# A change to a kernel

A Trainium2 kernel in raw Bass for eight cores. Each change is traced through the code before it is run; then its result is given, and at the end why.

## The inputs

The reference program's inputs, by name, type and shape, before any split over the cores:

~~~text
L0_attn_x: float32 [8, 2048, 1024]
L0_attn_Wq: float32 [1024, 1024]
L0_attn_Wk: float32 [1024, 1024]
L0_attn_Wv: float32 [1024, 1024]
L0_attn_Wo: float32 [1024, 1024]
L0_attn_gamma: float32 [1024]
L0_attn_beta: float32 [1024]
L0_attn_Wg1: float32 [1024, 64]
L0_attn_Wg2: float32 [64, 1024]
L0_ffn_W: float32 [1024, 1024]
L0_ffn_b: float32 [1024]
L0_ffn_lora_down: float32 [4, 100]
L0_ffn_lora_up: float32 [50, 4]
L0_ffn_down_aux: float32 [100, 1024]
L0_ffn_up_aux: float32 [1024, 50]
~~~

## The kernel

This version passes the check below. Parts that the changes do not touch are left out, as marked.

~~~python
import numpy as np
import ml_dtypes
import concourse.bass as bass
import concourse.mybir as mybir
from concourse.bass_utils import run_bass_kernel_spmd
F32 = mybir.dt.float32
BF16 = mybir.dt.bfloat16
I32 = mybir.dt.int32
AF = mybir.ActivationFunctionType
ALU = mybir.AluOpType
T = 2048
E = 1024
H = 16
DH = 64
CH = 128
NCH = T // CH
NPAIR = H // 2
NTILE = T // 128
TB = 256
NB = T // TB
EPS = 1e-5
NRING = 8
WQ, WK, WV, WF, WO = range(5)
BF = np.dtype(ml_dtypes.bfloat16)
def A(ten, row0, col0, dims, rowcount=None):
    stride = ten.shape[1]
    if rowcount is None:
        rowcount = ten.shape[0] - row0
    return bass.AP(ten, row0 * stride + col0, [[stride, rowcount]] + list(dims))
def _build_slopes(n):
    def po2(m):
        start = 2.0 ** (-(2.0 ** (-(np.log2(m) - 3))))
        return [start * start ** i for i in range(m)]
    if np.log2(n).is_integer():
        return po2(n)
    closest = 2 ** int(np.floor(np.log2(n)))
    return po2(closest) + _build_slopes(2 * closest)[0::2][: n - closest]
# ... lines 38 to 64 left out
        maskt=maskt.astype(BF), lamqb=lamqb.astype(BF), lamkb=lamkb.astype(BF),
        lamcb=lamcb.astype(BF), identb=np.eye(128, dtype=BF))
def block_steps(b, fill):
    g, h, t = 2 * b, 2 * b + 1, 2 * b + 4
    n = len(fill)
    at = {i: [] for i in range(-1, n)}
    after_o = max(fill.index(("O", b - 1, 3)), 7)
    after_f = fill.index(("F", b, 3)) if ("F", b, 3) in fill else 0
    at[-1] += ([("t1", b)] if b >= 2 else []) + [("s", g, 0)]
    at[0] += [("s", g, 1), ("kt", g)]
    if b == 1:
        at[1] += [("nt", 1)]
        at[3] += [("gd", b, 0)]
        at[4] += [("gd", b, 1)]
    else:
        at[1] += [("gd", b, 0)]
        at[3] += [("gd", b, 1)]
    at[2] += [("qkv", g), ("sv", g), ("kvm", g), ("ost", g), ("kvd", g + 1)]
    if b == 1:
        at[2] += [("y", 1)]
        at[4] += [("xst", 6), ("xst", 7)]
        at[5] += [("xn", 6), ("xn", 7)]
    at[5] += [("no", g)]
    at[after_o] += [("nt", g), ("s", h, 0)]
    at[after_o + 1] += [("s", h, 1), ("kt", h), ("y", g)]
    at[after_o + 2] += [("qkv", h), ("sv", h), ("kvm", h), ("ost", h), ("kvd", h + 1)]
    last = min(max(after_o + 5, 13), n - 3)
    if t < NTILE:
        at[max(after_f + 1, 9)] += [("xt", t)]
        at[max(after_f + 2, 12)] += [("xt", t + 1)]
    at[last] += [("no", h)]
    if t + 2 < NTILE:
        at[last] += [("xst", t + 2), ("xst", t + 3)]
        at[last + 1] += [("xn", t + 2), ("xn", t + 3)]
    at[last + 1] += [("nt", h), ("qh", g + 2), ("qh", h + 2)]
    at[min(last + 3, n - 1)] += [("y", h)]
    s = list(at[-1])
    for i, u in enumerate(fill):
        s.append(u)
        s += at[i]
    return s
def four(kind, b):
    return [(kind, b, u) for u in range(4)]
def make_steps():
    s = [("ld", WQ, 0), ("ld", WQ, 1), ("xst", 0), ("ld", WQ, 2), ("xst", 1), ("xn", 0), ("xt", 0),
         ("ld", WQ, 3), ("xn", 1), ("xt", 1)]
    s += [("st", WQ, 0, 0), ("st", WQ, 1, 0), ("xst", 2), ("ld", WQ, 4), ("xn", 2),
          ("st", WQ, 2, 0), ("xst", 3), ("ld", WQ, 5), ("xt", 2), ("st", WQ, 3, 0), ("xn", 3),
          ("st", WQ, 4, 0), ("xt", 3), ("ld", WQ, 6), ("ld", WQ, 7), ("small",)]
    s += [("ld", w, k) for w in (WK, WF, WV) for k in range(8)]
    s += [("st", WQ, 5, 0), ("st", WQ, 0, 1), ("st", WQ, 1, 1), ("st", WQ, 2, 1), ("st", WQ, 6, 0),
          ("st", WQ, 3, 1), ("st", WQ, 4, 1), ("st", WQ, 7, 0), ("st", WQ, 5, 1), ("st", WQ, 6, 1),
          ("st", WQ, 7, 1)]
    s += [("st", WK, 0, 0), ("st", WK, 1, 0), ("lp",), ("st", WK, 2, 0), ("lu", 0), ("lu", 1),
          ("st", WK, 3, 0), ("t1", 0), ("st", WK, 4, 0), ("t1", 1), ("st", WK, 5, 0), ("gd", 0, 0),
          ("st", WK, 6, 0), ("gd", 0, 1), ("st", WK, 7, 0)]
    for u in range(4):
        s += [("K", 1, u), ("st", WF, 2 * u, 0), ("st", WF, 2 * u + 1, 0)]
    for u in range(2):
        s += [("F", 1, u)] + [("st", WV, 4 * u + k, 0) for k in range(4)]
    s += [("ld", WO, k) for k in range(6)] + [("qh", 0), ("kvd", 0), ("qh", 1), ("ld", WO, 6),
                                              ("ld", WO, 7)]
    s += [("s", 0, 0), ("V", 1, 0), ("s", 0, 1), ("kt", 0), ("V", 1, 1), ("qkv", 0),
          ("sv", 0), ("kvm", 0), ("ost", 0), ("kvd", 1), ("V", 1, 2), ("s", 1, 0), ("F", 1, 2),
          ("xst", 4), ("xst", 5), ("V", 1, 3), ("s", 1, 1), ("kt", 1), ("F", 1, 3), ("no", 0),
          ("xn", 4), ("xn", 5), ("nt", 0), ("xt", 4), ("qkv", 1), ("sv", 1), ("kvm", 1), ("ost", 1),
          ("kvd", 2), ("qh", 2), ("qh", 3), ("xt", 5), ("y", 0), ("no", 1)]
    s += block_steps(1, four("Q", 2) + four("K", 2) + four("O", 0) + four("V", 2))
    for b in range(2, NB - 2):
        s += block_steps(b, four("O", b - 1) + four("F", b) + four("Q", b + 1) + four("K", b + 1)
                         + four("V", b + 1))
    b = NB - 2
    s += block_steps(b, four("O", b - 1) + four("Q", b + 1) + four("K", b + 1) + four("V", b + 1))
    b = NB - 1
    g, h = 2 * b, 2 * b + 1
    s += [("t1", b), ("s", g, 0), ("F", b - 1, 0), ("s", g, 1), ("kt", g), ("F", b - 1, 1),
          ("gd", b, 0), ("qkv", g), ("sv", g), ("kvm", g), ("ost", g), ("F", b - 1, 2), ("gd", b, 1),
          ("s", h, 0), ("F", b - 1, 3), ("s", h, 1), ("O", b - 1, 0), ("no", g), ("O", b - 1, 1),
          ("qkv", h), ("sv", h), ("ost", h), ("O", b - 1, 2), ("nt", g), ("O", b - 1, 3), ("F", b, 0),
          ("y", g), ("no", h), ("F", b, 1), ("F", b, 2), ("nt", h), ("F", b, 3), ("y", h),
          ("OL", 0, 0), ("OL", 0, 1), ("OL", 1, 0), ("OL", 1, 1)]
    return s
def build():
    nc = bass.Bass("TRN2", target_bir_lowering=False)
    dx = nc.dram_tensor("x", [T, E], F32, kind="ExternalInput").ap()
    dxt = nc.dram_tensor("xt", [NB * 128, 2048], F32, kind="ExternalInput").ap()
    dws = [nc.dram_tensor(n, [E, E], F32, kind="ExternalInput").ap()
           for n in ("wq", "wk", "wv", "wt", "wo")]
    dwg1 = nc.dram_tensor("wg1", [128, 512], F32, kind="ExternalInput").ap()
    dwg2 = nc.dram_tensor("wg2", [128, 512], F32, kind="ExternalInput").ap()
    dcol = nc.dram_tensor("cols", [128, 24], F32, kind="ExternalInput").ap()
    dldown = nc.dram_tensor("ldownt", [100, 4], F32, kind="ExternalInput").ap()
    dlup = nc.dram_tensor("lup", [50, 4], F32, kind="ExternalInput").ap()
    ddaux = nc.dram_tensor("daux", [100, E], F32, kind="ExternalInput").ap()
    duaux = nc.dram_tensor("uauxt", [50, E], F32, kind="ExternalInput").ap()
    dmaskt = nc.dram_tensor("maskt", [128, H * CH], BF16, kind="ExternalInput").ap()
    dlamqb = nc.dram_tensor("lamqb", [128, 1024], BF16, kind="ExternalInput").ap()
    dlamkb = nc.dram_tensor("lamkb", [128, 1024], BF16, kind="ExternalInput").ap()
    dlamcb = nc.dram_tensor("lamcb", [128, 512], BF16, kind="ExternalInput").ap()
    didb = nc.dram_tensor("identb", [128, 128], BF16, kind="ExternalInput").ap()
    dy = nc.dram_tensor("y", [NB * 128, 2048], F32, kind="ExternalOutput").ap()
    cur = 16768
    off = {}
    def mk(name, shape, dt, at=None):
        nonlocal cur
        size = shape[1] * (2 if dt == BF16 else 4)
        if at is None:
            cur = (cur + 63) // 64 * 64
            at = cur
            cur += size
        off[name] = at
        return nc.alloc_sbuf_tensor_at(name, shape, dt, offset=at)
    WS = [mk(n, [128, 8192], BF16) for n in ("WQ", "WK", "WV", "WF", "WO")]
    WG1 = mk("WG1", [128, 1024], BF16)
    WG2 = mk("WG2", [128, 512], BF16)
    RING = [mk(f"RING{i}", [128, 1024], F32) for i in range(NRING)]
    XN = [mk(f"XN{i}", [128, 1024], BF16) for i in range(2)]
    XNT = [mk(f"XNT{i}", [128, 2048], BF16) for i in range(2)]
    QT = [mk(f"QT{i}", [128, 2048], BF16) for i in range(2)]
    KT = [mk(f"KT{i}", [128, 2048], BF16) for i in range(2)]
    VO = [mk(f"VO{i}", [128, 2048], BF16) for i in range(2)]
    G = [mk(f"G{i}", [128, 2048], BF16) for i in range(2)]
    TH = mk("TH", [128, 2048], F32)
    UN = mk("UN", [128, 1024], BF16)
    YT = mk("YT", [128, 2048], BF16)
    SAB = mk("SAB", [128, 2048], BF16)
    QH = [mk(f"QH{i}", [128, 1024], BF16) for i in range(2)]
    KTM = mk("KTM", [128, 1024], BF16)
    KVS = [mk(f"KVS{i}", [128, 512], BF16) for i in range(2)]
    KVD = mk("KVD", [128, 512], BF16)
    ON = mk("ON", [128, 1024], BF16)
    SG = [mk(f"SG{i}", [128, 512], F32) for i in range(2)]
    MASKT = mk("MASKT", [128, 2048], BF16)
    LAMQB = mk("LAMQB", [128, 1024], BF16)
    LAMKB = mk("LAMKB", [128, 1024], BF16)
    LAMCB = mk("LAMCB", [128, 512], BF16)
    IDB = mk("IDB", [128, 128], BF16)
    WARM = mk("WARM", [128, 1], BF16)
# ... lines 203 to 205 left out
    COLS = mk("COLS", [128, 24], F32)
    HALF = mk("HALF", [128, 16], F32)
    BSX = [mk(f"BSX{i}", [128, 12], F32) for i in range(2)]
    BSO = [mk(f"BSO{i}", [128, 12], F32) for i in range(2)]
    MVX = [mk(f"MVX{i}", [128, 2], F32) for i in range(2)]
    RSX = [mk(f"RSX{i}", [128, 1], F32) for i in range(2)]
    MVO = [mk(f"MVO{i}", [128, 2], F32) for i in range(2)]
    RSO = [mk(f"RSO{i}", [128, 2], F32) for i in range(2)]
    VEX = [mk(f"VEX{i}", [128, 1], F32) for i in range(2)]
    VEO = [mk(f"VEO{i}", [128, 1], F32) for i in range(2)]
    EXPO = mk("EXPO", [128, 1], F32)
    LUPB = mk("LUPB", [50, 64], BF16)
    LDB = mk("LDB", [100, 64], BF16)
    assert cur <= 229344, f"sbuf over budget: {cur}"
    DAUXB = mk("DAUXB", [100, 1024], BF16, at=off["SAB"])
    UAUXB = mk("UAUXB", [50, 1024], BF16, at=off["SAB"] + 2048)
    PR = [nc.alloc_psum_tensor(f"pr{i}", [128, 512], F32) for i in range(4)]
    PS = nc.alloc_psum_tensor("ps", [128, 1024], F32)
    PO = nc.alloc_psum_tensor("po", [128, 1024], F32)
    BANK = [PR[0][:], PR[1][:], PS[:, 0:512], PS[:, 512:1024],
            PR[2][:], PR[3][:], PO[:, 0:512], PO[:, 512:1024]]
    def sem(name):
        return nc.alloc_semaphore(name)
# ... lines 229 to 247 left out
    s_xte = sem("xnt_stored")
    s_w = {(w, k): sem(f"w{w}_{k}_loaded") for w in range(5) for k in range(8)}
    s_kv0 = sem("kv_zeroed")
    s_u = sem("unit_summed")
    s_ua = sem("unit_stored_act")
    s_ud = sem("unit_stored_dve")
    s_qh = sem("qh_scaled")
    s_s = sem("scores_summed")
    s_mk = sem("scores_masked")
# ... lines 257 to 264 left out
    s_no = sem("o_normed")
    s_un = sem("o_affine")
    s_y = sem("y_ready")
    s_res = sem("residual_added")
    s_fin = sem("last_residual_added")
    STEPS = make_steps()
    LOADS = [("x", t) for t in range(6)]
    for b in range(NB):
        LOADS += [("r", b, 0), ("r", b, 1)]
        if 2 * b + 7 < NTILE:
            LOADS += [("x", 2 * b + 6), ("x", 2 * b + 7)]
    RPOS = {e: n for n, e in enumerate(LOADS)}
    def loaded(e):
        return s_ring[RPOS[e] % NRING], 16 * (RPOS[e] // NRING + 1)
    def slot(e):
        return RING[RPOS[e] % NRING]
    TURNS = []
    for st in STEPS:
        if st[0] in ("Q", "K", "V", "F", "O", "OL", "lp", "lu", "t1", "xt", "kt", "nt", "kvm"):
            TURNS.append(st)
        elif st[0] == "gd":
            TURNS += [st + (0,), st + (1,)]
    TURN = {u: n for n, u in enumerate(TURNS)}
    OTHER = {"xt": s_xte, "kt": s_ktm, "nt": s_un, "kvm": s_kv}
    STREAM = {}
    for st in STEPS:
        if st[0] == "st" and st[2] == 7:
            STREAM[st] = [("st", "QKVF"[st[1]], st[3], u) for u in range(4)]
    SUM, EMPTIED = {}, {}
    na, nd, nu = 0, 0, 0
    for st in STEPS:
        for u in STREAM.get(st, [st + (0,), st + (1,)] if st[0] == "gd" else [st]):
            if u[0] in OTHER:
                EMPTIED[u] = (OTHER[u[0]], u[1] + 1 + (u == ("nt", NCH - 1)))
            elif u in TURN or st in STREAM:
                nu += 1
                SUM[u] = nu
                if u[0] in ("O", "OL"):
                    nd += 1
                    EMPTIED[u] = (s_ud, nd)
                else:
                    na += 1
                    EMPTIED[u] = (s_ua, na)
    def bank(u):
        return PR[TURN[u] % 4]
    def bank16(u):
        return PR[TURN[u] % 4][:].bitcast(BF16)
    def summed(u):
        return s_u, SUM[u]
    def bank_free(u):
        n = TURN[u]
        if n >= 8:
            return EMPTIED[TURNS[n - 4]]
        return EMPTIED[("st", "Q", n % 4 // 2, n % 2)]
    def stored(kind, b, u):
        return EMPTIED.get((kind, b, u)) or EMPTIED[("st", kind, b, u)]
    WLOADS = [(w, k) for w in (WQ, WK, WF, WV, WO) for k in range(8)]
    def stream_bank(w, b, u):
        return BANK[4 * b + u if w == WQ else (2, 3, 6, 7)[u]]
    def sp_program(sp):
        sp.dma_start(out=IDB[:], in_=didb).then_inc(s_id, 16)
        def store(b, h):
            sp.wait_ge(s_res, 4 * b + 2 * h + 2)
            n = RPOS[("r", b, h)]
            sp.dma_start(out=dy[b * 128:(b + 1) * 128, h * 1024:(h + 1) * 1024],
                         in_=RING[n % NRING][:]).then_inc(s_out[n % NRING], 16)
        nout = [0] * NRING
        for n, e in enumerate(LOADS):
            i = n % NRING
            if n >= NRING:
                old = LOADS[n - NRING]
                if old[0] == "x":
                    sp.wait_ge(s_xn, old[1] + 1)
                elif old[0] == "r":
                    store(old[1], old[2])
                    nout[i] += 1
                    sp.wait_ge(s_out[i], 16 * nout[i])
            if e[0] == "x":
                if e[1] in (2, 3, 4):
                    sp.wait_ge(s_w[{2: (WQ, 0), 3: (WQ, 2), 4: (WV, 6)}[e[1]]], 16)
                src = dx[e[1] * 128:(e[1] + 1) * 128, :]
            else:
                src = dxt[e[1] * 128:(e[1] + 1) * 128, e[2] * 1024:(e[2] + 1) * 1024]
            sp.dma_start(out=RING[i][:], in_=src).then_inc(s_ring[i], 16)
            if e == ("x", 3):
                sp.dma_start(out=COLS[:], in_=dcol).then_inc(s_cols, 16)
                sp.wait_ge(s_w[(WV, 2)], 16)
                for dst, src in ((LAMQB, dlamqb), (MASKT, dmaskt), (LAMKB, dlamkb), (LAMCB, dlamcb)):
                    sp.dma_start(out=dst[:], in_=src).then_inc(s_m, 16)
        for e in LOADS[-NRING:]:
            if e[0] == "r" and e[1] < NB - 1:
                store(e[1], e[2])
                nout[RPOS[e] % NRING] += 1
        b = NB - 1
        for c in range(2):
            for u in range(2):
                n = RPOS[("r", b, u)]
                if c == 0:
                    sp.wait_ge(s_res, 4 * b + u + 1)
                else:
                    sp.wait_ge(s_fin, u + 1)
                sp.dma_start(
                    out=bass.AP(dy.tensor, b * 128 * 2048 + u * 1024 + c * 128,
                                [[2048, 128], [256, 4], [1, 128]]),
                    in_=A(RING[n % NRING], 0, c * 128, [[256, 4], [1, 128]])).then_inc(s_last, 16)
        for i in range(NRING):
            if nout[i]:
                sp.wait_ge(s_out[i], 16 * nout[i])
        sp.wait_ge(s_last, 64)
    def dve_program(dve):
        nst = 0
        def mean_var(lo, hi, bst, mv):
            nonlocal nst
            dve.bn_stats(out=bst[:, 0:6], in_=lo)
            dve.bn_stats(out=bst[:, 6:12], in_=hi).then_inc(s_bst, 1)
            nst += 1
            dve.wait_ge(s_bst, nst)
            return dve.bn_aggr(out=mv[:], in_=bst[:])
        for st in STEPS:
            kind = st[0]
            if kind == "xst":
                t = st[1]
                src = slot(("x", t))
                dve.wait_ge(*loaded(("x", t)))
                if t >= 2:
                    dve.wait_ge(s_xmv, t - 1)
                    dve.wait_ge(s_xn, t - 1)
                mean_var(src[:, 0:512], src[:, 512:1024], BSX[t % 2], MVX[t % 2]).then_inc(s_xmv, 1)
            elif kind == "xn":
                t = st[1]
# ... lines 395 to 435 left out
            elif kind == "y":
                g = st[1]
                b, c = g // 2, g % 2
                dve.wait_ge(s_un, g + 1)
                dve.wait_ge(*EMPTIED[("gd", b, 1, 1)])
                if b >= 1 and c == 0:
                    dve.wait_ge(*summed(("O", b - 1, 3)))
# ... lines 443 to 461 left out
            elif kind == "OL":
                c, u = st[1], st[2]
                n = 4 * (NB - 1) + 2 * c + u
                dve.wait_ge(*summed(st))
                dve.wait_ge(*stored("F", NB - 1, 2 * u + 1))
                dve.wait_ge(s_res, n - 1)
                dve.tensor_tensor(out=SG[n % 2][:], in0=bank(st)[:],
                                  in1=A(G[(NB - 1) % 2], 0, u * 1024 + c * 128, [[256, 4], [1, 128]]),
                                  op=ALU.mult).then_inc(s_ud, 1)
                if c == 1:
                    dve.wait_ge(*EMPTIED[st])
                    dve.wait_ge(*loaded(("r", NB - 1, u)))
                    acc = A(slot(("r", NB - 1, u)), 0, c * 128, [[256, 4], [1, 128]])
                    dve.tensor_tensor(out=acc, in0=acc,
                                      in1=A(SG[n % 2], 0, 0, [[128, 4], [1, 128]]),
                                      op=ALU.add).then_inc(s_fin, 1)
    def act_program(act):
        act.wait_ge(s_id, 16)
        act.activation(out=WARM[:], in_=IDB[:, 0:1], func=AF.Silu)
        def ffn_out(b, u, psum, st):
            if b >= 2:
                act.wait_ge(*EMPTIED[("O", b - 2, u)])
            if b == 0 and u == 0:
                act.wait_ge(s_cols, 16)
            for i in range(2):
                oc = 2 * u + i
                ins = act.activation(out=G[b % 2][:, oc * 256:(oc + 1) * 256],
                                     in_=psum[:, i * 256:(i + 1) * 256],
                                     func=AF.Silu, bias=COLS[:, oc:oc + 1])
            ins.then_inc(s_ua, 1)
        for st in STEPS:
            kind = st[0]
            if kind == "xt":
                t = st[1]
                act.wait_ge(s_xt, t + 1)
                act.activation(out=A(XNT[t // 2 % 2], 0, t % 2 * 128, [[256, 8], [1, 128]]),
                               in_=bank16(st), func=AF.Copy).then_inc(s_xte, 1)
            elif kind == "st" and st[2] == 7:
                w, b = st[1], st[3]
                for u in range(4):
                    v = ("st", "QKVF"[w], b, u)
                    act.wait_ge(*summed(v))
                    if w == WF:
                        ffn_out(b, u, stream_bank(w, b, u), v)
                    else:
                        act.activation(out=(QT, KT, VO)[w][b][:, u * 512:(u + 1) * 512],
                                       in_=stream_bank(w, b, u), func=AF.Silu).then_inc(s_ua, 1)
            elif kind == "lp":
# ... lines 510 to 514 left out
            elif kind == "lu":
                act.wait_ge(*summed(st))
                act.activation(out=U4[64:128, st[1] * 512:(st[1] + 1) * 512],
                               in_=bank(st)[64:128, :], func=AF.Copy).then_inc(s_ua, 1)
            elif kind == "t1":
                b = st[1]
                act.wait_ge(*summed(st))
# ... lines 522 to 525 left out
                ins.then_inc(s_ua, 1)
            elif kind == "gd":
                b, d = st[1], st[2]
                if b >= 1 and d == 0:
                    act.wait_ge(s_y, 2 * b)
                for r in range(2):
                    act.wait_ge(*summed(st + (r,)))
                    act.activation(out=A(TH, 0, (4 * d + r) * 256, [[512, 2], [1, 256]]),
                                   in_=A(bank(st + (r,)), 0, 0, [[256, 2], [1, 256]]),
                                   func=AF.Tanh, scale=0.5).then_inc(s_ua, 1)
            elif kind in ("Q", "K"):
                b, u = st[1], st[2]
                act.wait_ge(*summed(st))
                if kind == "Q" and u == 0 and b >= 2:
                    act.wait_ge(s_qh, 2 * b - 2)
                dst = QT if kind == "Q" else KT
                act.activation(out=dst[b % 2][:, u * 512:(u + 1) * 512],
                               in_=bank(st)[:], func=AF.Silu).then_inc(s_ua, 1)
            elif kind == "V":
                b, u = st[1], st[2]
                act.wait_ge(*summed(st))
                act.activation(out=VO[b % 2][:, u * 512:(u + 1) * 512],
                               in_=bank(st)[:], func=AF.Silu).then_inc(s_ua, 1)
            elif kind == "F":
                b, u = st[1], st[2]
                act.wait_ge(*summed(st))
                ffn_out(b, u, bank(st)[:], st)
            elif kind == "no":
                g = st[1]
                act.wait_ge(s_onm, g + 1)
                if g >= 1:
                    act.wait_ge(s_nt, g)
                act.activation(out=ON[:], in_=A(PO, 0, 0, [[64, 8], [512, 2], [1, 64]]),
                               func=AF.Identity, bias=RSO[g % 2][:, 1:2],
                               scale=RSO[g % 2][:, 0:1]).then_inc(s_no, 1)
            elif kind == "nt":
                g = st[1]
                act.wait_ge(s_nt, g + 1)
# ... lines 564 to 567 left out
                for f in range(8):
                    ins = act.activation(out=UN[:, f * 128:(f + 1) * 128],
                                         in_=bank16(st)[:, f * 128:(f + 1) * 128],
                                         func=AF.Identity, bias=HALF[:, 8 + f:9 + f],
                                         scale=HALF[:, f:f + 1])
                    if g == NCH - 1 and f == 3:
                        ins.then_inc(s_un, 1)
                ins.then_inc(s_un, 1)
    def pe_program(pe):
        def transposes(st, src):
            for f in range(8):
                mm = pe.matmul(bank16(st)[:, f * 128:(f + 1) * 128], src(f), IDB[:],
                               start=(f == 0), stop=(f == 7), is_transpose=True)
            return mm
        def low_rank(b, u, bank0, bank1):
            for j in range(2):
                for r, out in ((0, bank0), (1, bank1)):
                    oc = 2 * (u + r) + j
                    pe.matmul(out[:, j * 256:(j + 1) * 256],
                              U4[64 + 32 * r:96 + 32 * r, oc * 128:(oc + 1) * 128],
                              D4[b % 2][64 + 32 * r:96 + 32 * r, :],
                              start=(j == 0), stop=False, tile_position=(64 + 32 * r, 0))
        for st in STEPS:
# ... lines 591 to 611 left out
            elif kind == "st":
                w, k, b = st[1], st[2], st[3]
                pe.wait_ge(s_w[(w, k)], 16)
                if k == 0 and w == WQ:
                    pe.wait_ge(s_xte, 2 * b + 2)
                for u in range(4):
                    if k == 0 and w == WK:
                        pe.wait_ge(*EMPTIED[("st", "Q", u // 2, 2 + u % 2)])
                    elif k == 0 and w != WQ:
                        pe.wait_ge(*EMPTIED[("st", "K" if w == WF else "F", 0, u)])
                    if k == 0 and w == WF and u % 2 == 0:
                        if u == 0:
                            pe.wait_ge(*EMPTIED[("t1", b)])
                        pe.wait_ge(*EMPTIED[("st", "K", 0, u + 1)])
                        low_rank(b, u, stream_bank(w, b, u), stream_bank(w, b, u + 1))
                    if w == WV:
                        c, n = u // 2, u % 2
                        mm = pe.matmul(stream_bank(w, b, u),
                                       XNT[b][:, k * 256 + c * 128:k * 256 + (c + 1) * 128],
                                       WS[w][:, k * 1024 + n * 512:k * 1024 + (n + 1) * 512],
                                       start=(k == 0), stop=(k == 7))
                    else:
                        for j in range(2):
                            oc = 2 * u + j
                            mm = pe.matmul(stream_bank(w, b, u)[:, j * 256:(j + 1) * 256],
                                           WS[w][:, k * 1024 + oc * 128:k * 1024 + (oc + 1) * 128],
                                           XNT[b][:, k * 256:(k + 1) * 256],
                                           start=(k == 0 and j == 0 and w != WF),
                                           stop=(k == 7 and j == 1))
                    if k == 7:
                        mm.then_inc(s_u, 1)
# ... lines 643 to 655 left out
            elif kind == "t1":
                b = st[1]
                pe.wait_ge(*bank_free(st))
                pe.wait_ge(s_xte, 2 * b + 2)
                if b == 0:
                    pe.wait_ge(*EMPTIED[("lp",)])
                for k in range(8):
                    mm = pe.matmul(bank(st)[:, 0:256], WG1[:, k * 128:(k + 1) * 128],
                                   XNT[b % 2][:, k * 256:(k + 1) * 256],
                                   start=(k == 0), stop=(k == 7))
                mm.then_inc(s_u, 1)
            elif kind == "gd":
                b, d = st[1], st[2]
                u0, u1 = st + (0,), st + (1,)
                pe.wait_ge(*bank_free(u0))
                pe.wait_ge(*bank_free(u1))
                pe.wait_ge(*EMPTIED[("t1", b)])
                for i in range(2):
                    m0 = pe.matmul(bank(u0)[:, i * 256:(i + 1) * 256],
# ... lines 675 to 679 left out
                                   start=(i == 0), stop=(i == 1), tile_position=(64, 0))
                m0.then_inc(s_u, 1)
                m1.then_inc(s_u, 1)
            elif kind in ("Q", "K", "F", "O"):
                b, u = st[1], st[2]
                w = {"Q": WQ, "K": WK, "F": WF, "O": WO}[kind]
                src = YT if kind == "O" else XNT[b % 2]
                pe.wait_ge(*bank_free(st))
                if kind == "F" and u % 2 == 0:
                    if u == 0:
                        pe.wait_ge(*EMPTIED[("t1", b)])
                    pe.wait_ge(*bank_free((kind, b, u + 1)))
                    low_rank(b, u, bank(st), bank((kind, b, u + 1)))
                if kind == "O" and b == 0 and u == 0:
                    for k in range(8):
                        pe.wait_ge(s_w[(WO, k)], 16)
                if kind == "O" and u == 0:
                    pe.wait_ge(s_y, 2 * b + 2)
                if kind == "Q" and u == 0:
                    pe.wait_ge(s_xte, 2 * b + 2)
                for j in range(2):
                    oc = 2 * u + j
                    for k in range(8):
                        mm = pe.matmul(bank(st)[:, j * 256:(j + 1) * 256],
                                       WS[w][:, k * 1024 + oc * 128:k * 1024 + (oc + 1) * 128],
                                       src[:, k * 256:(k + 1) * 256],
                                       start=(j == 0 and k == 0 and kind != "F"),
                                       stop=(j == 1 and k == 7))
                mm.then_inc(s_u, 1)
            elif kind == "V":
                b, u = st[1], st[2]
                c, n = u // 2, u % 2
                pe.wait_ge(*bank_free(st))
                for k in range(8):
                    mm = pe.matmul(bank(st)[:],
                                   XNT[b % 2][:, k * 256 + c * 128:k * 256 + (c + 1) * 128],
                                   WS[WV][:, k * 1024 + n * 512:k * 1024 + (n + 1) * 512],
                                   start=(k == 0), stop=(k == 7))
                mm.then_inc(s_u, 1)
            elif kind == "OL":
                c, u = st[1], st[2]
                pe.wait_ge(*bank_free(st))
                for k in range(8):
                    if k % 4 == 0:
                        pe.wait_ge(s_y, 2 * (NB - 1) + c + 1 + c * (k // 4))
                    for j in range(4):
                        oc = 4 * u + j
                        mm = pe.matmul(bank(st)[:, j * 128:(j + 1) * 128],
                                       WS[WO][:, k * 1024 + oc * 128:k * 1024 + (oc + 1) * 128],
                                       YT[:, k * 256 + c * 128:k * 256 + (c + 1) * 128],
                                       start=(j == 0 and k == 0), stop=(j == 3 and k == 7))
                mm.then_inc(s_u, 1)
            elif kind == "s":
# ... lines 733 to 735 left out
                pe.wait_ge(*stored("K", b, 2 * w + 1))
                if g == 0 and w == 0:
                    pe.wait_ge(*EMPTIED[("st", "V", 0, 1)])
                else:
                    pe.wait_ge(s_mk, 2 * g + w)
                for i in range(4):
                    col = (4 * w + i) * 256 + c * 128
                    for r in range(2):
                        mm = pe.matmul(PS[:, r * 512 + i * 128:r * 512 + (i + 1) * 128],
                                       KT[b % 2][r * 64:(r + 1) * 64, col:col + 128],
                                       QT[b % 2][r * 64:(r + 1) * 64, col:col + 128],
                                       start=(i == 0), stop=(i == 3), tile_position=(64 * r, 0))
                mm.then_inc(s_s, 1)
            elif kind == "qkv":
                g = st[1]
                pe.wait_ge(s_qh, g + 1)
                if g == 0:
                    pe.wait_ge(s_kv0, 1)
                    pe.wait_ge(*EMPTIED[("st", "V", 0, 3)])
                else:
                    pe.wait_ge(s_kv, g)
                    pe.wait_ge(s_no, g)
                for p in range(8):
                    for r in range(2):
                        pe.matmul(PO[:, r * 512 + p * 64:r * 512 + (p + 1) * 64],
                                  QH[g % 2][r * 64:(r + 1) * 64, p * 128:(p + 1) * 128],
                                  KVS[g % 2][r * 64:(r + 1) * 64, p * 64:(p + 1) * 64],
                                  start=(p == 0), stop=False, tile_position=(64 * r, 0))
            elif kind == "sv":
                g = st[1]
                b, c = g // 2, g % 2
                pe.wait_ge(s_mk, 2 * g + 2)
                pe.wait_ge(*stored("V", b, 2 * c + 1))
                for p in range(8):
                    for r in range(2):
                        col = (p // 4) * 1024 + r * 512 + (p % 4) * 128
                        mm = pe.matmul(PO[:, r * 512 + p * 64:r * 512 + (p + 1) * 64],
                                       SAB[:, col:col + 128],
                                       VO[b % 2][:, c * 1024 + (2 * p + r) * 64:
                                                 c * 1024 + (2 * p + r + 1) * 64],
                                       start=False, stop=(p == 7))
                mm.then_inc(s_o, 1)
            elif kind == "kvm":
                g = st[1]
                b, c = g // 2, g % 2
# ... lines 781 to 790 left out
    def pool_program(pool):
# ... lines 792 to 796 left out
        for st in STEPS:
            kind = st[0]
            if kind == "ld":
# ... lines 800 to 803 left out
                if n >= 6:
                    pool.wait_ge(s_w[WLOADS[n - 6]], 16)
                pool.dma_start(out=WS[w][:, k * 1024:(k + 1) * 1024],
                               in_=dws[w][k * 128:(k + 1) * 128, :]).then_inc(s_w[(w, k)], 16)
            elif kind == "small":
                pool.wait_ge(s_zero, 2)
# ... lines 810 to 815 left out
                for i in range(2):
                    pool.dma_start(out=LDB[:, 32 * i:32 * i + 4], in_=dldown).then_inc(s_c, 16)
                    pool.dma_start(out=LUPB[:, 32 * i:32 * i + 4], in_=dlup).then_inc(s_c, 16)
            elif kind == "xst":
                t = st[1]
                pool.wait_ge(s_xmv, t + 1)
# ... lines 822 to 826 left out
                pool.tensor_tensor(out=RSX[t % 2][:], in0=VEX[t % 2][:], in1=EXPO[:],
                                   op=ALU.pow).then_inc(s_xrs, 1)
            elif kind == "ost":
                g = st[1]
                pool.wait_ge(s_omv, g + 1)
# ... lines 832 to 842 left out
            elif kind == "qh" and st[1] < NCH:
                g = st[1]
                b, c = g // 2, g % 2
                pool.wait_ge(*stored("Q", b, 3))
                if g == 0:
                    pool.wait_ge(s_m, 4 * 16)
                if g >= 2:
                    pool.wait_ge(s_o, g - 1)
                pool.tensor_tensor(out=A(QH[g % 2], 0, 0, [[128, 8], [1, 128]]),
                                   in0=A(QT[b % 2], 0, c * 128, [[256, 8], [1, 128]]),
                                   in1=A(LAMQB, 0, 0, [[128, 8], [1, 128]]),
                                   op=ALU.mult).then_inc(s_qh, 1)
            elif kind == "kvd" and st[1] < NCH - 1:
                g = st[1]
                if g == 0:
                    pool.wait_ge(s_kv0, 1)
                else:
                    pool.wait_ge(s_kv, g)
                pool.tensor_tensor(out=KVD[:], in0=KVS[g % 2][:], in1=LAMCB[:],
                                   op=ALU.mult).then_inc(s_kvd, 1)
            elif kind == "O":
# ... lines 864 to 869 left out
                pool.tensor_tensor(out=acc, in0=acc, in1=SG[n % 2][:],
                                   op=ALU.add).then_inc(s_res, 1)
            elif kind == "OL" and st[1] == 0:
                c, u = st[1], st[2]
                n = 4 * (NB - 1) + 2 * c + u
                e = ("r", NB - 1, u)
                pool.wait_ge(*EMPTIED[st])
                pool.wait_ge(*loaded(e))
# ... lines 878 to 887 left out
_NC_CACHE = {}
# ... lines 889 to 897 left out
    def cont(a):
        return np.ascontiguousarray(a, dtype=f32)
# ... lines 900 to 917 left out
    xt = np.ascontiguousarray(
        xs.reshape(8, NB, TB, 8, 128).transpose(0, 1, 4, 3, 2).reshape(8, NB * 128, 2048))
# ... lines 920 to 925 left out
~~~

## The check

Each version is built for the chip and then run in the instruction-level simulator with its race detector on. The run must end, and the outputs must be finite and agree with the reference within bounds. A version can fail by a data race, a semaphore race, a deadlock, NaN or inf, wrong values, a read of memory that it has not written, or a refusal by the build. The simulator fills memory that was never written with NaN and refuses most reads of bytes that still belong to an earlier tile.

## Change 1, to the kernel above

~~~diff
--- before.py
+++ after.py
@@ -19,7 +19,7 @@
 TB = 256
 NB = T // TB
 EPS = 1e-5
-NRING = 8
+NRING = 6
 WQ, WK, WV, WF, WO = range(5)
 BF = np.dtype(ml_dtypes.bfloat16)
 def A(ten, row0, col0, dims, rowcount=None):
@@ -68,36 +68,33 @@
     g, h, t = 2 * b, 2 * b + 1, 2 * b + 4
     n = len(fill)
     at = {i: [] for i in range(-1, n)}
-    after_o = max(fill.index(("O", b - 1, 3)), 7)
-    after_f = fill.index(("F", b, 3)) if ("F", b, 3) in fill else 0
-    at[-1] += ([("t1", b)] if b >= 2 else []) + [("s", g, 0)]
+    at[-1] += [("t1", b + 1), ("s", g, 0)]
     at[0] += [("s", g, 1), ("kt", g)]
-    if b == 1:
-        at[1] += [("nt", 1)]
+    if b <= 2:
+        at[1] += [("nt", g - 1)]
+        at[2] += [("qkv", g), ("sv", g), ("kvm", g), ("ost", g), ("kvd", g + 1), ("y", g - 1)]
         at[3] += [("gd", b, 0)]
         at[4] += [("gd", b, 1)]
     else:
         at[1] += [("gd", b, 0)]
-        at[3] += [("gd", b, 1)]
-    at[2] += [("qkv", g), ("sv", g), ("kvm", g), ("ost", g), ("kvd", g + 1)]
+        at[2] += [("qkv", g), ("sv", g), ("kvm", g), ("ost", g), ("kvd", g + 1), ("gd", b, 1)]
+    at[5] += [("no", g)]
+    at[7] += [("nt", g), ("s", h, 0)]
+    at[8] += [("s", h, 1), ("kt", h), ("y", g)]
+    at[9] += [("qkv", h), ("sv", h), ("kvm", h), ("ost", h), ("kvd", h + 1)]
+    if t < NTILE:
+        at[4] += [("xt", t)]
+        at[6] += [("xt", t + 1)]
+    if t + 2 < NTILE:
+        at[n - 2] += [("xst", t + 2), ("xst", t + 3)]
+        at[n - 1] += [("xn", t + 2), ("xn", t + 3)]
     if b == 1:
-        at[2] += [("y", 1)]
-        at[4] += [("xst", 6), ("xst", 7)]
-        at[5] += [("xn", 6), ("xn", 7)]
-    at[5] += [("no", g)]
-    at[after_o] += [("nt", g), ("s", h, 0)]
-    at[after_o + 1] += [("s", h, 1), ("kt", h), ("y", g)]
-    at[after_o + 2] += [("qkv", h), ("sv", h), ("kvm", h), ("ost", h), ("kvd", h + 1)]
-    last = min(max(after_o + 5, 13), n - 3)
-    if t < NTILE:
-        at[max(after_f + 1, 9)] += [("xt", t)]
-        at[max(after_f + 2, 12)] += [("xt", t + 1)]
-    at[last] += [("no", h)]
-    if t + 2 < NTILE:
-        at[last] += [("xst", t + 2), ("xst", t + 3)]
-        at[last + 1] += [("xn", t + 2), ("xn", t + 3)]
-    at[last + 1] += [("nt", h), ("qh", g + 2), ("qh", h + 2)]
-    at[min(last + 3, n - 1)] += [("y", h)]
+        at[n - 1] += [("no", h)]
+    else:
+        at[max(n - 5, 13)] += [("no", h)]
+        at[max(n - 4, 14)] += [("nt", h)]
+        at[max(n - 2, 15)] += [("y", h)]
+    at[n - 1] += [("qh", g + 2), ("qh", h + 2)]
     s = list(at[-1])
     for i, u in enumerate(fill):
         s.append(u)
@@ -107,37 +104,38 @@
     return [(kind, b, u) for u in range(4)]
 def make_steps():
     s = [("ld", WQ, 0), ("ld", WQ, 1), ("xst", 0), ("ld", WQ, 2), ("xst", 1), ("xn", 0), ("xt", 0),
-         ("ld", WQ, 3), ("xn", 1), ("xt", 1)]
-    s += [("st", WQ, 0, 0), ("st", WQ, 1, 0), ("xst", 2), ("ld", WQ, 4), ("xn", 2),
-          ("st", WQ, 2, 0), ("xst", 3), ("ld", WQ, 5), ("xt", 2), ("st", WQ, 3, 0), ("xn", 3),
-          ("st", WQ, 4, 0), ("xt", 3), ("ld", WQ, 6), ("ld", WQ, 7), ("small",)]
+         ("ld", WQ, 3), ("xn", 1), ("xt", 1)] + [("ld", WQ, k) for k in range(4, 8)]
+    s += [("st", WQ, 0, 0), ("st", WQ, 1, 0), ("xst", 2), ("xn", 2), ("small",), ("xst", 3), ("xn", 3)]
     s += [("ld", w, k) for w in (WK, WF, WV) for k in range(8)]
-    s += [("st", WQ, 5, 0), ("st", WQ, 0, 1), ("st", WQ, 1, 1), ("st", WQ, 2, 1), ("st", WQ, 6, 0),
-          ("st", WQ, 3, 1), ("st", WQ, 4, 1), ("st", WQ, 7, 0), ("st", WQ, 5, 1), ("st", WQ, 6, 1),
-          ("st", WQ, 7, 1)]
+    s += [("st", WQ, 2, 0), ("xt", 2), ("st", WQ, 3, 0), ("xt", 3), ("st", WQ, 4, 0), ("st", WQ, 0, 1),
+          ("st", WQ, 1, 1), ("st", WQ, 5, 0), ("st", WQ, 2, 1), ("st", WQ, 6, 0), ("st", WQ, 3, 1),
+          ("st", WQ, 4, 1), ("st", WQ, 7, 0), ("st", WQ, 5, 1), ("st", WQ, 6, 1), ("st", WQ, 7, 1)]
     s += [("st", WK, 0, 0), ("st", WK, 1, 0), ("lp",), ("st", WK, 2, 0), ("lu", 0), ("lu", 1),
           ("st", WK, 3, 0), ("t1", 0), ("st", WK, 4, 0), ("t1", 1), ("st", WK, 5, 0), ("gd", 0, 0),
           ("st", WK, 6, 0), ("gd", 0, 1), ("st", WK, 7, 0)]
     for u in range(4):
         s += [("K", 1, u), ("st", WF, 2 * u, 0), ("st", WF, 2 * u + 1, 0)]
-    for u in range(2):
-        s += [("F", 1, u)] + [("st", WV, 4 * u + k, 0) for k in range(4)]
+    s += [("xst", 4), ("xst", 5), ("xn", 4), ("xn", 5)]
+    for k, u in enumerate(four("F", 1) + four("Q", 2)):
+        s += [u, ("st", WV, k, 0)]
+        if k == 2:
+            s += [("xt", 4), ("xt", 5)]
     s += [("ld", WO, k) for k in range(6)] + [("qh", 0), ("kvd", 0), ("qh", 1), ("ld", WO, 6),
                                               ("ld", WO, 7)]
     s += [("s", 0, 0), ("V", 1, 0), ("s", 0, 1), ("kt", 0), ("V", 1, 1), ("qkv", 0),
-          ("sv", 0), ("kvm", 0), ("ost", 0), ("kvd", 1), ("V", 1, 2), ("s", 1, 0), ("F", 1, 2),
-          ("xst", 4), ("xst", 5), ("V", 1, 3), ("s", 1, 1), ("kt", 1), ("F", 1, 3), ("no", 0),
-          ("xn", 4), ("xn", 5), ("nt", 0), ("xt", 4), ("qkv", 1), ("sv", 1), ("kvm", 1), ("ost", 1),
-          ("kvd", 2), ("qh", 2), ("qh", 3), ("xt", 5), ("y", 0), ("no", 1)]
-    s += block_steps(1, four("Q", 2) + four("K", 2) + four("O", 0) + four("V", 2))
-    for b in range(2, NB - 2):
-        s += block_steps(b, four("O", b - 1) + four("F", b) + four("Q", b + 1) + four("K", b + 1)
+          ("sv", 0), ("kvm", 0), ("ost", 0), ("kvd", 1), ("V", 1, 2), ("s", 1, 0), ("V", 1, 3),
+          ("s", 1, 1), ("kt", 1), ("no", 0), ("K", 2, 0), ("nt", 0), ("K", 2, 1), ("qkv", 1), ("sv", 1),
+          ("kvm", 1), ("ost", 1), ("kvd", 2), ("K", 2, 2), ("xst", 6), ("xst", 7), ("y", 0), ("K", 2, 3),
+          ("no", 1), ("xn", 6), ("xn", 7), ("qh", 2), ("qh", 3)]
+    s += block_steps(1, four("V", 2) + four("O", 0) + four("F", 2))
+    for b in range(2, NB - 3):
+        s += block_steps(b, four("Q", b + 1) + four("O", b - 1) + four("K", b + 1) + four("F", b + 1)
                          + four("V", b + 1))
-    b = NB - 2
-    s += block_steps(b, four("O", b - 1) + four("Q", b + 1) + four("K", b + 1) + four("V", b + 1))
+    for b in range(NB - 3, NB - 1):
+        s += block_steps(b, four("Q", b + 1) + four("O", b - 1) + four("K", b + 1) + four("V", b + 1))
     b = NB - 1
     g, h = 2 * b, 2 * b + 1
-    s += [("t1", b), ("s", g, 0), ("F", b - 1, 0), ("s", g, 1), ("kt", g), ("F", b - 1, 1),
+    s += [("s", g, 0), ("F", b - 1, 0), ("s", g, 1), ("kt", g), ("F", b - 1, 1),
           ("gd", b, 0), ("qkv", g), ("sv", g), ("kvm", g), ("ost", g), ("F", b - 1, 2), ("gd", b, 1),
           ("s", h, 0), ("F", b - 1, 3), ("s", h, 1), ("O", b - 1, 0), ("no", g), ("O", b - 1, 1),
           ("qkv", h), ("sv", h), ("ost", h), ("O", b - 1, 2), ("nt", g), ("O", b - 1, 3), ("F", b, 0),
@@ -179,8 +177,8 @@
     WG2 = mk("WG2", [128, 512], BF16)
     RING = [mk(f"RING{i}", [128, 1024], F32) for i in range(NRING)]
     XN = [mk(f"XN{i}", [128, 1024], BF16) for i in range(2)]
-    XNT = [mk(f"XNT{i}", [128, 2048], BF16) for i in range(2)]
-    QT = [mk(f"QT{i}", [128, 2048], BF16) for i in range(2)]
+    XNT = [mk(f"XNT{i}", [128, 2048], BF16) for i in range(3)]
+    QT = [mk(f"QT{i}", [128, 2048], BF16) for i in range(3)]
     KT = [mk(f"KT{i}", [128, 2048], BF16) for i in range(2)]
     VO = [mk(f"VO{i}", [128, 2048], BF16) for i in range(2)]
     G = [mk(f"G{i}", [128, 2048], BF16) for i in range(2)]
@@ -268,11 +266,11 @@
     s_res = sem("residual_added")
     s_fin = sem("last_residual_added")
     STEPS = make_steps()
-    LOADS = [("x", t) for t in range(6)]
+    LOADS = [("x", t) for t in range(8)]
     for b in range(NB):
         LOADS += [("r", b, 0), ("r", b, 1)]
-        if 2 * b + 7 < NTILE:
-            LOADS += [("x", 2 * b + 6), ("x", 2 * b + 7)]
+        if 2 * b + 9 < NTILE:
+            LOADS += [("x", 2 * b + 8), ("x", 2 * b + 9)]
     RPOS = {e: n for n, e in enumerate(LOADS)}
     def loaded(e):
         return s_ring[RPOS[e] % NRING], 16 * (RPOS[e] // NRING + 1)
@@ -340,15 +338,18 @@
                     nout[i] += 1
                     sp.wait_ge(s_out[i], 16 * nout[i])
             if e[0] == "x":
-                if e[1] in (2, 3, 4):
-                    sp.wait_ge(s_w[{2: (WQ, 0), 3: (WQ, 2), 4: (WV, 6)}[e[1]]], 16)
+                if e[1] in (2, 3, 4, 6):
+                    sp.wait_ge(s_w[{2: (WQ, 0), 3: (WQ, 1), 4: (WF, 4), 6: (WV, 7)}[e[1]]], 16)
                 src = dx[e[1] * 128:(e[1] + 1) * 128, :]
             else:
+                if e == ("r", 0, 0):
+                    sp.wait_ge(s_w[(WO, 3)], 16)
                 src = dxt[e[1] * 128:(e[1] + 1) * 128, e[2] * 1024:(e[2] + 1) * 1024]
             sp.dma_start(out=RING[i][:], in_=src).then_inc(s_ring[i], 16)
             if e == ("x", 3):
                 sp.dma_start(out=COLS[:], in_=dcol).then_inc(s_cols, 16)
-                sp.wait_ge(s_w[(WV, 2)], 16)
+            if e == ("x", 5):
+                sp.wait_ge(s_w[(WV, 5)], 16)
                 for dst, src in ((LAMQB, dlamqb), (MASKT, dmaskt), (LAMKB, dlamkb), (LAMCB, dlamcb)):
                     sp.dma_start(out=dst[:], in_=src).then_inc(s_m, 16)
         for e in LOADS[-NRING:]:
@@ -494,7 +495,7 @@
             if kind == "xt":
                 t = st[1]
                 act.wait_ge(s_xt, t + 1)
-                act.activation(out=A(XNT[t // 2 % 2], 0, t % 2 * 128, [[256, 8], [1, 128]]),
+                act.activation(out=A(XNT[t // 2 % 3], 0, t % 2 * 128, [[256, 8], [1, 128]]),
                                in_=bank16(st), func=AF.Copy).then_inc(s_xte, 1)
             elif kind == "st" and st[2] == 7:
                 w, b = st[1], st[3]
@@ -661,7 +662,7 @@
                     pe.wait_ge(*EMPTIED[("lp",)])
                 for k in range(8):
                     mm = pe.matmul(bank(st)[:, 0:256], WG1[:, k * 128:(k + 1) * 128],
-                                   XNT[b % 2][:, k * 256:(k + 1) * 256],
+                                   XNT[b % 3][:, k * 256:(k + 1) * 256],
                                    start=(k == 0), stop=(k == 7))
                 mm.then_inc(s_u, 1)
             elif kind == "gd":
@@ -683,7 +684,7 @@
             elif kind in ("Q", "K", "F", "O"):
                 b, u = st[1], st[2]
                 w = {"Q": WQ, "K": WK, "F": WF, "O": WO}[kind]
-                src = YT if kind == "O" else XNT[b % 2]
+                src = YT if kind == "O" else XNT[b % 3]
                 pe.wait_ge(*bank_free(st))
                 if kind == "F" and u % 2 == 0:
                     if u == 0:
@@ -712,7 +713,7 @@
                 pe.wait_ge(*bank_free(st))
                 for k in range(8):
                     mm = pe.matmul(bank(st)[:],
-                                   XNT[b % 2][:, k * 256 + c * 128:k * 256 + (c + 1) * 128],
+                                   XNT[b % 3][:, k * 256 + c * 128:k * 256 + (c + 1) * 128],
                                    WS[WV][:, k * 1024 + n * 512:k * 1024 + (n + 1) * 512],
                                    start=(k == 0), stop=(k == 7))
                 mm.then_inc(s_u, 1)
@@ -743,7 +744,7 @@
                     for r in range(2):
                         mm = pe.matmul(PS[:, r * 512 + i * 128:r * 512 + (i + 1) * 128],
                                        KT[b % 2][r * 64:(r + 1) * 64, col:col + 128],
-                                       QT[b % 2][r * 64:(r + 1) * 64, col:col + 128],
+                                       QT[b % 3][r * 64:(r + 1) * 64, col:col + 128],
                                        start=(i == 0), stop=(i == 3), tile_position=(64 * r, 0))
                 mm.then_inc(s_s, 1)
             elif kind == "qkv":
@@ -849,7 +850,7 @@
                 if g >= 2:
                     pool.wait_ge(s_o, g - 1)
                 pool.tensor_tensor(out=A(QH[g % 2], 0, 0, [[128, 8], [1, 128]]),
-                                   in0=A(QT[b % 2], 0, c * 128, [[256, 8], [1, 128]]),
+                                   in0=A(QT[b % 3], 0, c * 128, [[256, 8], [1, 128]]),
                                    in1=A(LAMQB, 0, 0, [[128, 8], [1, 128]]),
                                    op=ALU.mult).then_inc(s_qh, 1)
             elif kind == "kvd" and st[1] < NCH - 1:
~~~

### Trace

1. The hunks, in order.
- `NRING` 8 to 6: `RING`, `s_ring`, `s_out` and their modular counts.
- `block_steps`: `t1` moves a block ahead; `xt`, `gd`, `no`, `nt`, `y`, `xst`, `xn`, `qh` get new places.
- `make_steps`: prologue reordered; Q of block 2, K of block 2 and F of block 1 move early; later fills reordered.
- `XNT` and `QT`: two buffers become three.
- `LOADS`: eight x tiles first, then pairs `2b+8`, `2b+9`.
- `sp_program`: new waits on `s_w`; LAM and mask loads move after x5.
- ACT `xt` write: `XNT[t // 2 % 3]`.
- PE `t1`, the Q/K/F source and V: `XNT[b % 3]`.
- PE `s`: `QT[b % 3]`. Pool `qh`: `QT[b % 3]`.

2. Space. Two ring slots of 1024 fp32 give back 2 * 4096 = 8192 bytes per partition. One more `XNT` and one more `QT`, each 2048 bf16, take 2 * 4096 = 8192 bytes. All sizes are multiples of 64, so `cur` does not change and the budget assert holds as before.

3. Ring with six slots. Positions: x0..x7 at 0..7, r(0) at 8 and 9, x8 and x9 at 10 and 11, r(1) at 12 and 13, x10 at 14. x6 (slot 0) waits `s_xn >= 1`; r(0,0) (slot 2) waits for xn of tile 2; x10 reuses slot 2 after `store(0, 0)`, which needs the O(0) residual. O(0) is in block 1's fill, and xst 10 comes at the end of block 2. x12 at 18 replaces r(1,0), whose O(1) is in block 2, and its xst is in block 3. `LOADS[-6:]` is r(5), r(6), r(7), so the tail stores r(5) and r(6). Does SP hang on its new waits? x4 waits (WF, 4), x6 waits (WV, 7), both issued by Pool before its xst 4; r(0,0) waits (WO, 3), issued before qh 0. None depends on a later SP load.

4. `XNT`. ACT writes `t // 2 % 3`; the unrolled readers use `b % 3`, and the stream readers use `XNT[b]` with b 0 or 1, the same. In block b, tiles 2b+4 and 2b+5 go to buffer (b+2) % 3, last used by block b-1. F, Q, K and V of b-1 have been issued before on PE for b up to 5, and the copy follows an `xt` transpose in PE order (the Trainium skill says matmuls complete in program order). F(6) and F(7) come late, but no xt is left by then. This closes.

5. `t1` and the rest of the schedule. `t1(2)` in block 1 needs `s_xte >= 6`; xt 4 and 5 are in the prologue. F(b+1) follows O(b-1) in each fill, and `ffn_out` waits `EMPTIED[("O", b - 2, u)]`, so G is free. K(2,0) follows kt(1) on PE, so KT[0] is free. V(2) follows kvm(1). For blocks 1 and 2, `nt(g-1)` and `y(g-1)` come at indices 1 and 2, ahead of O at index 4 and gd at index 3, so `act.wait_ge(s_y, 2 * b)` can be met.

6. `QT`: who writes it? The new readers are `QT[b % 3]` in `s` and `qh`. The writers on ACT are the stream, `(QT, KT, VO)[w][b]` for b 0 and 1, and the unit branch:
`dst = QT if kind == "Q" else KT`
`out=dst[b % 2][:, u * 512:(u + 1) * 512]`.
No hunk touches these two lines. By hand: Q(2) is written to QT[0] and read from QT[2]; Q(3) to QT[1], read from QT[0]; Q(4) to QT[0], read from QT[1]; Q(5) to QT[1], read from QT[2]; Q(6) and Q(7) to QT[0] and QT[1], read from QT[0] and QT[1]. Is QT[2] written under any other name? The printed aliases are `DAUXB` and `UAUXB` over `SAB`; lines 203 to 205 are left out, and by its printed uses `U4` belongs to the low-rank operands. The printed lines show no write to QT[2].

7. Does anything fail before the first read of QT[2]? Q(2,0) on ACT waits `s_qh >= 2 * 2 - 2 = 2`, so qh(0) and qh(1) have read QT[0]. Is this a deadlock, as Q(2) now precedes qh(0) in STEPS? Pool reaches qh(0) after WO loads 0 to 5 and xst 5, which need DMA and DVE work but not Q(2)'s evacuation; `stored("Q", 0, 3)` and `s_m` are early. It closes without a cycle.

8. Is the Q(2) write to QT[0] a race with `s(0, 0)`? In STEPS ("Q", 2, 3) precedes ("st", WV, 7, 0), so ACT writes Q(2) first and V's stream after. `s(0, 0)` waits `EMPTIED[("st", "V", 0, 1)]`, a later `s_ua` count of the same ACT queue, which the Trainium skill describes as strict FIFO. So the reads are ordered after the overwrite. The scores of chunks 0 and 1 use block 2's Q: finite but wrong values, visible only when outputs are compared.

9. First reads of QT[2]. Block 1 ends with `("qh", g + 2), ("qh", h + 2)`, that is qh(4) and qh(5) with b = 2. qh(4) waits `stored("Q", 2, 3)`, long met, and `s_o >= 3`, then reads `A(QT[2], 0, 0, ...)`. In block 2, `s(4, 0)` also reads QT[2] on PE. All these bytes are unwritten, and the simulator holds NaN there. This happens on every schedule.

10. Later races. Q(4,0) writes QT[0] after `s_qh >= 6`, covering qh(0) to qh(5). But qh(6) and qh(7), with b = 3, read QT[0]. They are issued at the end of block 2 on Pool, and nothing printed makes ACT's Q(4,0) wait for them: PE waits for `s_qh` 7 only at qkv(6), after Q(4,0)'s matmuls. That is an unordered pair, one block later than step 9's read.

11. Weighing. The certain fault met first is the read of QT[2] by qh(4): it stops the run as a read of never-written memory, or else carries NaN on. The overwritten scores of chunks 0 and 1 are earlier in time but silent until the comparison, and the qh(6)/Q(4) race comes later. The forecast is a failure by the unwritten QT[2], with a NaN report or a race report as less likely forms of the first message.

Verdict before the run: it reads memory that it has not written, or goes out of bounds (chance of passing: 2 in 100).

### Result

The version read memory that it had not written, or went out of bounds.

~~~text
RuntimeError: Attempt to read data for sbuf tensor QT2_63 (id: 26) accessed memory that's uninitialized
~~~

## Trying a fix

Steps 6 and 9 found it: `QT2_63` is the third buffer, `QT[2]`, read through `QT[b % 3]` by `qh` and `s`, while the ACT unit branch still writes `dst[b % 2]`. A repair must index Q by three there and leave K at two.

~~~diff
--- before.py
+++ after.py
@@ -540,6 +540,6 @@
                 if kind == "Q" and u == 0 and b >= 2:
                     act.wait_ge(s_qh, 2 * b - 2)
-                dst = QT if kind == "Q" else KT
-                act.activation(out=dst[b % 2][:, u * 512:(u + 1) * 512],
+                dst = QT[b % 3] if kind == "Q" else KT[b % 2]
+                act.activation(out=dst[:, u * 512:(u + 1) * 512],
                                in_=bank(st)[:], func=AF.Silu).then_inc(s_ua, 1)
             elif kind == "V":
~~~

Q(2) now fills `QT[2]`, so chunks 0 and 1 keep block 0's Q. Each Q(b) replaces Q(b-3); the kept wait for `s_qh` 2b-2 covers its `qh` readers, and PE order covers `s`. Step 10's pair disappears, and no space is added. The remaining risk is a second fault in the large reordering, such as a left-out `D4` or `YT` wait; the printed orders of `t1`, F, `y` and the six-slot ring close. Chance of passing: 88 in 100.

The patched version passed the check.

The pass confirms that the write of Q with `b % 3` cures the fault; the patched version was not run on a chip. K keeps two buffers, and nothing of the change is undone. The wait kept, for `2 * b - 2`, is stricter than three buffers need: Q(2) still waits for qh(0) and qh(1), though neither reads QT[2]. The forecast's "Each Q(b) replaces Q(b-3)" holds only from Q(3) on.

## Why change 1 failed

The deciding rule comes from the code, and the failing run agrees: the writer and the readers of a rotated buffer must pick the same copy for a block. Before the change both sides used `b % 2`, so they always agreed.

A chip would be harmed too: by the code, the scores of blocks 0 and 2 to 5 would come from the wrong blocks' Q or from whatever QT[2] held. Not run on a chip.

The trace in hindsight. The forecast was right. Step 6 decided it by finding the unchanged writer, and step 9 placed the first read; the message does not say which read stopped the run, and qh(4) is likely.

Step 5 is false in "F(b+1) follows O(b-1) in each fill": only the fills of blocks 1 to 4 hold F(b+1). Those of blocks 5 and 6 hold none, and F(6) and F(7) come in the closing block.

Step 6 rested partly on left-out lines when it placed `U4`; the message settles that QT[2] was unwritten when read.

By the code, the silent overwrite in step 8 had taken place before the failing read, but the run stopped before any outputs were compared. The unordered qh(6) and Q(4) pair in step 10 was not reached. The patched version has neither: Q(2) goes to QT[2] and Q(4) to QT[1].

To carry over. When a buffer's rotation count changes, list every writer and reader of that buffer and check that all of them pick the same copy for each block under the new count, and that the wait guarding its reuse counts back by at most the new number of blocks.
